# A change to a kernel

A Trainium2 kernel in raw Bass. Each change is traced through the code before it is run; then its result is given, and at the end why.

## The inputs

From the reference program:

~~~python
kernel_name = 'mk_flamingo_gated_d2_seqx_r8_1964a2'
~~~

The reference program's inputs, by name, type and shape:

~~~text
x: float32 [4, 256, 256]
ctx_2048: float32 [4, 256, 256]
g_xattn: float32 [2]
g_ffn: float32 [2]
L0_ffn_w_router: float32 [256, 16]
L0_ffn_we1: float32 [16, 256, 128]
L0_ffn_we3: float32 [16, 256, 128]
L0_ffn_we2: float32 [16, 128, 256]
L0_ffn_ws1: float32 [256, 512]
L0_ffn_ws3: float32 [256, 512]
L0_ffn_ws2: float32 [512, 256]
L1_xattn_wq: float32 [256, 256]
L1_xattn_bq: float32 [256]
L1_xattn_wkv: float32 [512, 256]
L1_xattn_bkv: float32 [512]
L1_xattn_wp: float32 [256, 256]
L1_xattn_bp: float32 [256]
L1_ffn_router_w: float32 [8, 256]
L1_ffn_gate_up_proj: float32 [8, 256, 1024]
L1_ffn_down_proj: float32 [8, 512, 256]
L1_ffn_shared_gate_w: float32 [256, 512]
L1_ffn_shared_up_w: float32 [256, 512]
L1_ffn_shared_down_w: float32 [512, 256]
~~~

## The kernel

This version passes the check below. Parts that the changes do not touch are left out, as marked.

~~~python
from contextlib import ExitStack
import numpy as np
import concourse.bass as bass
from concourse import mybir
ALU = mybir.AluOpType
ACT = mybir.ActivationFunctionType
AX = mybir.AxisListType
F32 = mybir.dt.float32
BF16 = mybir.dt.bfloat16
F16 = mybir.dt.float16
I32 = mybir.dt.int32
U32 = mybir.dt.uint32
F32R = mybir.dt.float32r
P = 128
D = 256
KC = D // P
BANK = 512
NH = 16
DH = D // NH
SPLIT = 4
# ... lines 21 to 26 left out
def program(nc, x, ctx_2048, g_xattn, g_ffn, w_router0, we1, we3, we2, ws1, ws3, ws2,
            wq, bq, wkv, bkv, wp, bp, router1, gate_up, down, sgate, sup, sdown, out):
    B, S, _ = x.shape
    T = B * S
    C = T // P
    CB = S // P
    HC = C // 2
    E0, _, H0 = we1.shape
    E1, _, F2 = gate_up.shape
    I1 = F2 // 2
    HALF = BANK
    NHALF = T // HALF
# ... lines 39 to 41 left out
    U0 = U0S + U0R
    UNITS = U0 + U1S
    U1A = U1S // 2
    TOPK0 = 4
    HP = NH // 2
    VW = NH * (DH + 1) + 32 - (DH + 1)
# ... lines 48 to 55 stand in the diff
        def sb(name, shape, dt=F32, stack=es):
            return stack.enter_context(nc.sbuf_tensor(name, shape, dt))
        def sem(name):
            return es.enter_context(nc.semaphore(name))
        ps = es.enter_context(nc.psum_tensor("ps", [P, 8, BANK], F32))
        xd = nc.dram_tensor("dispatched", [NT * P, D], F32)
        yd = nc.dram_tensor("expert_out", [NT * P, D], F32)
        X = sb("X", [P, C, D])
# ... lines 64 to 66 left out
        QC = sb("QC", [P, C, D], BF16)
        QXT = sb("QXT", [P, KC, T], BF16)
        WQT = sb("WQT", [P, KC, D], BF16)
        WPT = sb("WPT", [P, KC, D], BF16)
        gates = sb("gates", [P, 4])
        tg = sb("tg", [P, 4])
        bq_b = sb("bq_b", [P, D])
        bp_b = sb("bp_b", [P, D])
        swq_b = sb("swq_b", [P, D])
        swp_b = sb("swp_b", [P, D])
        ident = sb("ident", [P, P])
        ident_b = sb("ident_b", [P, P], BF16)
        ident_h = sb("ident_h", [P, P], F16)
        ones = sb("ones", [P, P])
        ones_b = sb("ones_b", [P, P], BF16)
        before = sb("before", [P, P], BF16)
        zero = sb("zero", [P, D])
        rt0 = sb("rt0", [P, KC, E0])
        rt0h = sb("rt0h", [P, KC, E0], F32R)
        rt0l = sb("rt0l", [P, KC, E0], F32R)
# ... lines 87 to 97 left out
        sw = sb("sw", [P, 2, KC])
        rw = sb("rw", [P, 2, KC])
# ... lines 100 to 106 left out
        pr = sb("pr", [P, C, E0])
        lg = sb("lg", [P, C, E0])
        oh = sb("oh", [P, C, E0])
        tw = sb("tw", [P, C, E0])
        red = sb("red", [P, C])
# ... lines 112 to 131 left out
        with ExitStack() as early:
            KT = sb("KT", [P, HP, T], F16, early)
            V = sb("V", [P, C, VW], F32, early)
# ... lines 135 to 155 stand in the diff
            QT = sb("QT", [P, HP, T], F16, early)
            QS = [sb(f"QS{i}", [P, NH, SPLIT, DH], F16, early) for i in range(2)]
            OT = [sb(f"OT{i}", [P, BANK], F32, early) for i in range(2)]
            PT = [sb(f"PT{i}", [P, 2, CB, S], F32, early) for i in range(2)]
        UW = KC * P * 2 + D
        wraw = [sb(f"wraw{i}", [P, UW]) for i in range(2)]
        whi = [sb(f"whi{i}", [P, UW], F32R) for i in range(2)]
# ... lines 163 to 165 left out
        hH = [sb(f"hH{i}", [P, HALF], F32R) for i in range(NHALF)]
        hL = [sb(f"hL{i}", [P, HALF], F32R) for i in range(NHALF)]
# ... lines 168 to 176 left out
        ld = {n: sem("ld_" + n) for n in ("x", "ctx", "gates", "wq", "wp", "wkv", "rt0", "rt1", "bias", "bkv")}
        s_const0 = sem("s_const0")
        s_const = sem("s_const")
        s_const2 = sem("s_const2")
        s_step = sem("s_step")
        s_tanh = sem("s_tanh")
        s_tr = sem("s_tr")
        s_trc = sem("s_trc")
        s_amw = sem("s_amw")
# ... lines 186 to 189 left out
        s_cv = sem("s_cv")
# ... lines 191 to 193 left out
        s_wquant = sem("s_wquant")
        s_swB = sem("s_swB")
        s_swr = sem("s_swr")
# ... lines 197 to 202 stand in the diff
        s_rth = sem("s_rth")
        s_rt1l = sem("s_rt1l")
        s_rtl = sem("s_rtl")
        s_xl = sem("s_xl")
# ... lines 207 to 212 stand in the diff
        s_ktr = sem("s_ktr")
        s_ktc = sem("s_ktc")
        s_wld = [sem(f"s_wld{i}") for i in range(2)]
        s_whi = sem("s_whi")
# ... lines 217 to 222 left out
        s_dn = sem("s_dn")
        s_comb = sem("s_comb")
# ... lines 225 to 261 left out
        s_wg = sem("s_wg")
# ... lines 263 to 273 left out
        s_yst = [sem(f"s_yst{i}") for i in range(2)]
        s_yg = [sem(f"s_yg{i}") for i in range(C)]
        s_last = sem("s_last")
# ... lines 277 to 282 stand in the diff
            return ap[:, :, 0:NH * (DH + 1)].rearrange("p c (h d) -> p c h d", h=NH)[:, :, :, w]
        def tok(ap):
            return ap.rearrange("b (s p) d -> p (b s) d", p=P)
        def split_buf(u):
            return u % 3 if u < U0 else (u - U0) % 2
        def unit_weights(u):
# ... lines 289 to 294 left out
            u -= U0R
            f = slice(u * P, (u + 1) * P)
            return (sgate[:, f], sup[:, f], sdown[f, :])
# ... lines 298 to 311 stand in the diff
                a, b, d = unit_weights(u)
                w = wraw[u % 2]
                sp.dma_start(w[:, 0:KC * P].rearrange("p (c f) -> p c f", c=KC),
                             a.rearrange("(c p) f -> p c f", p=P)).then_inc(s_wld[u % 2], 16)
                sp.dma_start(w[:, KC * P:2 * KC * P].rearrange("p (c f) -> p c f", c=KC),
                             b.rearrange("(c p) f -> p c f", p=P)).then_inc(s_wld[u % 2], 16)
                sp.dma_start(w[:, 2 * KC * P:], d).then_inc(s_wld[u % 2], 16)
            load_unit(0)
# ... lines 320 to 325 stand in the diff
            for u in range(2, U0):
# ... lines 327 to 339 stand in the diff
                load_unit(u)
            for e in range(E1):
                sp.dma_start(WD[:, e], down[e].rearrange("(j p) d -> p j d", p=P)).then_inc(s_wdl, 16)
            def load_tile(i):
                sp.dma_start(xt[i % 2][:], xd[i * P:(i + 1) * P, :]).then_inc(s_xt[i % 2], 16)
            def store_tile(i):
                sp.wait_ge(s_yt, i + 1)
                sp.dma_start(yd[i * P:(i + 1) * P, :], yt[i % 2][:]).then_inc(s_yst[i % 2], 16)
            sp.wait_ge(s_scat, 16 * C)
            load_tile(0)
            load_tile(1)
            for u in range(U0 + 2, UNITS):
                sp.wait_ge(s_whi, u - 1)
                sp.wait_ge(s_wlo, u - 1)
                load_unit(u)
            for i in range(2, NT):
                sp.wait_ge(s_xtr, i - 1)
# ... lines 357 to 360 left out
            for c in range(C):
                sp.wait_ge(s_last, c + 1)
                sp.dma_start(tok(out)[:, c, :], X[:, c, :]).then_inc(s_out, 16)
            sp.wait_ge(s_out, 16 * C)
        @block.gpsimd
        def _(pool):
            for m in (ident, ident_b, ident_h):
                nc.gpsimd.memset(m[:], 0.0).then_inc(s_const0, 1)
            nc.gpsimd.memset(ones[:], 1.0).then_inc(s_const, 1)
            for i, m in enumerate((ident, ident_b, ident_h)):
                pool.wait_ge(s_const0, i + 1)
                nc.gpsimd.affine_select(out=m[:], in_=m[:], compare_op=ALU.not_equal, fill=1.0, base=0,
                                        pattern=[[-1, P]], channel_multiplier=1).then_inc(s_const, 1)
            nc.gpsimd.memset(V[:, :, NH * (DH + 1):], 1.0)
            nc.gpsimd.memset(heads(V[:], slice(DH, DH + 1)), 1.0).then_inc(s_const, 1)
            nc.gpsimd.memset(zero[:], 0.0).then_inc(s_const2, 1)
            nc.gpsimd.memset(ones_b[:], 1.0).then_inc(s_const2, 1)
            nc.gpsimd.memset(MS[:], 0.0).then_inc(s_const2, 1)
            nc.gpsimd.memset(selh[:], 0.0).then_inc(s_const2, 1)
            nc.gpsimd.iota(down_idx[:], pattern=[[-1, E0]], base=E0, channel_multiplier=0,
                           allow_small_or_imprecise_dtypes=True).then_inc(s_const2, 1)
            nc.gpsimd.iota(tile_idx[:], pattern=[[1, NT]], base=0, channel_multiplier=0,
                           allow_small_or_imprecise_dtypes=True).then_inc(s_const2, 1)
            for h in range(2):
                c = slice(h * HC, (h + 1) * HC)
                pool.wait_ge(s_cv, h + 1)
                pool.wait_ge(s_exp2, h + 1)
# ... lines 388 to 397 stand in the diff
            def split_weights(u):
                pool.wait_ge(s_whi, u + 1)
                w = split_buf(u)
                nc.gpsimd.tensor_tensor(wlo[w][:], wraw[u % 2][:], whi[w][:].bitcast(F32),
                                        ALU.subtract).then_inc(s_wlo, 1)
            def low_hidden(u, t):
                pool.wait_ge(s_hh, NHALF * u + t + 1)
                nc.gpsimd.tensor_tensor(hL[t][:], hF[t][:], hH[t][:].bitcast(F32), ALU.subtract).then_inc(s_hl, 1)
            def units(u0, u1):
                for u in range(u0, u1):
                    low_hidden(u, 0)
# ... lines 409 to 416 stand in the diff
                nc.gpsimd.tensor_tensor(W3[:, c, :], W3[:, c, :], bq_b[:], ALU.add).then_inc(s_qbias, 1)
            def query_low(c):
                pool.wait_ge(s_qhi, c + 1)
                qv = W3[:, c, :].rearrange("p (h d) -> p h d", h=NH)
# ... lines 421 to 423 left out
            pool.wait_ge(s_swr, 1)
# ... lines 425 to 455 left out
        def _(act):
            def copy_out(name, k, dst, src_of, dt=F32):
                j = JOB[name] + k
                act.wait_ge(s_tr, j + 1)
                bank = ps[:, 6 + j % 2, :]
                if dt is not F32:
                    bank = bank.bitcast(dt)
                nc.scalar.copy(dst, src_of(bank)).then_inc(s_trc, 1)
            def kc_view(n):
                return lambda b: b[:, 0:KC * n].rearrange("p (k n) -> p k n", k=KC)
            def norm_half(n, chunks):
                act.wait_ge(s_lnst, n)
                for c in chunks:
                    ins = nc.scalar.activation(XN[:, c, :], X[:, c, :], ACT.Identity, bias=nmr[:, c:c + 1],
                                               scale=rstd[:, c:c + 1])
# ... lines 471 to 480 stand in the diff
                    ins = nc.scalar.activation(CV[:, i // KC, (i % KC) * P:(i % KC + 1) * P],
                                               CX[:, i // KC, (i % KC) * P:(i % KC + 1) * P], ACT.Copy,
                                               scale=wrq[:, i:i + 1])
                ins.then_inc(s_cv, 1)
# ... lines 485 to 498 stand in the diff
                for g in (0, 2):
                    ins = nc.scalar.copy(KS[c % 2][:, :, g, :], kv[:, 0:D].rearrange("p (h d) -> p h d", h=NH))
                ins.then_inc(s_khi, 1)
# ... lines 502 to 530 stand in the diff
                        act.wait_ge(s_up, NHALF * u + t + 1)
                        if u:
                            act.wait_ge(s_h, NHALF * (u - 1) + t + 1)
                        nc.scalar.activation(sil[t][:], ps[:, 2 * t, :], ACT.Silu).then_inc(s_sil, 1)
                        act.wait_ge(s_h, NHALF * u + t + 1)
                        if u:
                            act.wait_ge(s_dn, NHALF * (u - 1) + t + 1)
# ... lines 538 to 544 stand in the diff
                    act.wait_ge(s_qtr, c - 1)
                for g in (0, 1):
                    ins = nc.scalar.copy(QS[c % 2][:, :, g, :], W3[:, c, :].rearrange("p (h d) -> p h d", h=NH))
# ... lines 548 to 564 left out
            def row_maxima(b):
                act.wait_ge(s_mtr, b + 1)
                if b:
                    act.wait_ge(s_st, b * HP)
                nc.scalar.copy(MT[:], ps[:, 0, :].bitcast(F16)[:, 0:S]).then_inc(s_mt, 1)
            def sums_out(b, g):
                act.wait_ge(s_pv, b * HP + (g + 1) * HP // 2)
                if b:
                    act.wait_ge(s_ovt, 2 * (b - 1) + g + 1)
                nc.scalar.copy(OT[g][:], ps[:, 6 + g, :]).then_inc(s_ovc, 1)
            def tail(b, part):
                cols = slice(b * S, (b + 1) * S)
                if part == 0:
                    act.wait_ge(s_otr, b + 1)
                    nc.scalar.copy(QXT[:, :, cols], kc_view(S)(ps[:, 7, :].bitcast(BF16))).then_inc(s_ot, 1)
# ... lines 580 to 631 left out
        def _(dve):
            nsteps = [0]
            def step(ins):
                nsteps[0] += 1
                ins.then_inc(s_step, 1)
                dve.wait_ge(s_step, nsteps[0])
            def bc(ap, n):
                return ap.unsqueeze(2).to_broadcast([ap.shape[0], ap.shape[1], n])
# ... lines 640 to 644 left out
            def quant_int8(dst, src, scratch, inv):
                for c in range(src.shape[1]):
                    ins = nc.vector.tensor_scalar(scratch[:, c, :], src[:, c, :], inv[:, c:c + 1], ROUND_INT,
                                                  ALU.mult, ALU.add)
                step(ins)
                step(nc.vector.tensor_scalar(scratch, scratch, ROUND_INT + 127.0, ROUND_INT - 127.0,
                                             ALU.min, ALU.max))
                return nc.vector.tensor_scalar(dst, scratch, ROUND_INT, None, ALU.subtract)
            def int8_scales(s, inv, src):
                step(nc.vector.tensor_reduce(s, src, AX.X, ALU.max, apply_absolute_value=True))
                step(nc.vector.tensor_scalar(s, s, 1.0 / 127.0, 1e-8, ALU.mult, ALU.max))
                step(nc.vector.reciprocal(inv, s))
# ... lines 657 to 672 left out
            def norm_chunks(lo, hi):
                for c in range(lo, hi):
                    ins = nc.vector.tensor_scalar(XN[:, c, :], X[:, c, :], rstd[:, c:c + 1], nmr[:, c:c + 1],
                                                  ALU.mult, ALU.add)
                return ins
            def layernorm(n):
                norm_stats(0, C).then_inc(s_lnst, 1)
# ... lines 680 to 697 stand in the diff
            step(nc.vector.tensor_reduce(m16[:], ps[0:2 * C, 0, 0:P], AX.X, ALU.max))
            nc.vector.tensor_scalar(dg16[:], ident[0:2 * C, 0:2 * C], m16[:], None, ALU.mult).then_inc(s_dg, 1)
            dve.wait_ge(s_amwB, 1)
# ... lines 701 to 704 left out
            dve.wait_ge(ld["x"], 16)
            layernorm(1)
            for h in range(2):
                dve.wait_ge(s_cv, h + 1)
                c = slice(h * HC, (h + 1) * HC)
                power(W2[:, c], CV[:, c]).then_inc(s_exp2, 1)
            j = JOB["router1"]
            dve.wait_ge(s_trc, j + 1)
            nc.vector.tensor_tensor(rt1l[:], ps[:, 6 + j % 2, 0:KC * E1].rearrange("p (k n) -> p k n", k=KC),
                                    rt1h[:].bitcast(F32), ALU.subtract).then_inc(s_rt1l, 1)
# ... lines 715 to 720 left out
            dve.wait_ge(s_tr, JOB["ctx_q"] + 2)
            for h in range(2):
                c = slice(h * HC, (h + 1) * HC)
                step(nc.vector.tensor_tensor(blocks(CV[:, c]), blocks(XN[:, c]), bc(rx[:, h * C:(h + 1) * C], P),
                                             ALU.mult))
                step(power(W2[:, c], CV[:, c]))
# ... lines 727 to 747 stand in the diff
            for c in range(C):
                dve.wait_ge(s_a0mm, c + 1)
# ... lines 750 to 761 left out
            nc.vector.tensor_tensor(rt0l[:], rt0[:], rt0h[:].bitcast(F32), ALU.subtract).then_inc(s_rtl, 1)
            for k in range(4):
                j = JOB["xn2"] + k
                dve.wait_ge(s_trc, j + 1)
                nc.vector.tensor_tensor(XL[:, :, k * 256:(k + 1) * 256],
                                        ps[:, 6 + j % 2, :].rearrange("p (k n) -> p k n", k=KC),
                                        XH[:, :, k * 256:(k + 1) * 256].bitcast(F32), ALU.subtract).then_inc(s_xl, 1)
# ... lines 769 to 775 left out
            def top_four(k):
                if k == 0:
                    dve.wait_ge(s_lexp, 1)
                    dve.wait_ge(s_const2, 6)
                    step(nc.vector.tensor_reduce(red[:], pr[:], AX.X, ALU.add))
                    step(nc.vector.reciprocal(red2[:], red[:]))
                    step(nc.vector.tensor_tensor(pr[:], pr[:], bc(red2[:], E0), ALU.mult))
                    step(nc.vector.tensor_copy(lg[:], pr[:]))
                pick_first(lg[:], E0, red[:])
                step(nc.vector.scalar_tensor_tensor(lg[:], oh[:], -2.0, lg[:], ALU.mult, ALU.add))
                if k == TOPK0 - 1:
                    step(nc.vector.tensor_scalar(oh[:], lg[:], 0.0, None, ALU.is_lt))
                    step(nc.vector.tensor_tensor(tw[:], pr[:], oh[:], ALU.mult))
                    step(nc.vector.tensor_reduce(red[:], tw[:], AX.X, ALU.add))
                    step(nc.vector.reciprocal(red2[:], red[:]))
                    step(nc.vector.tensor_scalar(red2[:], red2[:], TOPK0 / (TOPK0 + 1.0), tg[:, 2:3],
                                                 ALU.mult, ALU.mult))
                    step(nc.vector.tensor_tensor(cw0[:], tw[:], bc(red2[:], E0), ALU.mult))
            def combine(u, t, weight):
                dve.wait_ge(s_dn, NHALF * u + t + 1)
                if u:
                    dve.wait_ge(s_comb, NHALF * (u - 1) + t + 1)
                for i in range(CH):
# ... lines 799 to 805 stand in the diff
                dve.wait_ge(s_sil, NHALF * u + t + 1)
                if u:
                    dve.wait_ge(s_hl, NHALF * (u - 1) + t + 1)
# ... lines 809 to 827 stand in the diff
            def quant_half(h):
                c = slice(h * HC, (h + 1) * HC)
                dve.wait_ge(s_xnA, 3 + h)
                int8_scales(sx[:, c], rx[:, c], XN[:, c])
                quant_int8(QC[:, c], XN[:, c], W3[:, c], rx[:, c]).then_inc(s_x3q, 1)
# ... lines 833 to 837 left out
            dve.wait_ge(s_comb, NHALF * U0)
# ... lines 839 to 843 left out
            def score_max(b, r):
                n = b * SR + r
                c2, q = r // (NH // 4), r % (NH // 4)
                bank = 2 * (r % 2) if b == 0 else 0
                dve.wait_ge(s_smm, n + 1)
                nc.vector.tensor_reduce(mx[:, c2, 4 * q:4 * q + 4].rearrange("p (i two) -> p two i", two=2),
                                        ps[:, bank:bank + 2, :].rearrange("p a (i m) -> p a i m", i=2),
                                        AX.X, ALU.max).then_inc(s_smax, 1)
# ... lines 852 to 872 left out
            def tail(b, part):
# ... lines 874 to 893 left out
                if part == 3:
                    dve.wait_ge(s_x4h, b + 1)
                    cols = slice(b * S, (b + 1) * S)
# ... lines 897 to 997 left out
            for c in range(C):
                dve.wait_ge(s_yg[c], 16)
                dve.wait_ge(s_comb, NHALF * UNITS)
# ... lines 1001 to 1003 left out
        def _(pe):
            def transposes(bank, pieces, idn, dt=F32):
                if dt is not F32:
                    bank = bank.bitcast(dt)
                at = 0
                for src in pieces:
                    rows, cols = src.shape
                    ins = nc.tensor.transpose(bank[0:cols, at:at + rows], src, idn[0:rows, 0:rows])
                    at += rows
                return ins
            def to_bank(name, k, pieces, idn, dt=F32):
                j = JOB[name] + k
                if j >= 2:
                    pe.wait_ge(s_trc, j - 1)
                transposes(ps[:, 6 + j % 2, :], pieces, idn, dt).then_inc(s_tr, 1)
            def chunk_pieces(src, k, n):
                return [src[:, c, i * P:(i + 1) * P] for i in range(KC) for c in range(k * n, (k + 1) * n)]
            def three(o, hi, lo, rhi, rlo, first, last):
                nc.tensor.matmul(o, lo, rhi, start=first, stop=False)
# ... lines 1023 to 1045 stand in the diff
                pe.wait_ge(s_ctxq, k + 1)
                pe.wait_ge(s_rt1l, 1)
# ... lines 1048 to 1080 stand in the diff
                for k in range(KC):
# ... lines 1082 to 1087 stand in the diff
                        ins = three(o[:, n * E:(n + 1) * E], XH[:, k, c * P:(c + 1) * P], XL[:, k, c * P:(c + 1) * P],
                                    rh[:, k, :], rl[:, k, :], k == 0, k == KC - 1)
                return ins
            for k in range(4):
                if k == 0:
                    pe.wait_ge(s_xnD, 2)
                if k == 2:
                    pe.wait_ge(s_xnA, 2)
# ... lines 1096 to 1104 stand in the diff
                    pe.wait_ge(s_h, NHALF * (u - 1) + t + 1)
                cols = slice(t * HALF, (t + 1) * HALF)
                for i in range(2):
                    for k in range(KC):
                        f = slice((i * KC + k) * P, (i * KC + k + 1) * P)
                        ins = three(ps[:, 2 * t + i, :], whi[w][:, f], wlo[w][:, f], XH[:, k, cols], XL[:, k, cols],
                                    k == 0, k == KC - 1)
                ins.then_inc(s_up, 1)
# ... lines 1113 to 1142 stand in the diff
                for c in range(k * HC, (k + 1) * HC):
                    if c >= 2:
                        pe.wait_ge(s_qscale, c - 1)
# ... lines 1146 to 1149 left out
            def queries_turn(c):
# ... lines 1151 to 1155 left out
                transposes(ps[:, head_bank(c), :], head_pieces(QS[c % 2]), ident_h, F16).then_inc(s_qtr, 1)
            def scores(b, r):
                c2, q = r // (NH // 4), r % (NH // 4)
                n = b * SR + r
                bank = 0
                if b == 0:
                    bank = 2 * (r % 2)
# ... lines 1163 to 1278 left out
            def tile_in(i):
# ... lines 1280 to 1282 left out
                bank = ps[:, 4, 0:D]
# ... lines 1284 to 1347 left out
~~~

## The check

Each version is built for the chip and then run in the instruction-level simulator with its race detector on. The run must end, and the outputs must be finite and agree with the reference within bounds. A version can fail by a data race, a semaphore race, a deadlock, NaN or inf, wrong values, a read of memory that it has not written, or a refusal by the build. The simulator fills memory that was never written with NaN and refuses most reads of bytes that still belong to an earlier tile.

## Change 1, to the kernel above

~~~diff
--- before.py
+++ after.py
@@ -48,8 +48,8 @@
     JI = I1 // P
     NT = T // P + E1 - 1
     JOB, n = {}, 0
-    for name, count in (("wq", 1), ("wp", 1), ("wkv", 2), ("ctx", 4), ("router1", 1), ("ctx_q", 2), ("x_q", 2),
-                        ("xn2", 4), ("xn3_q", 2)):
+    for name, count in (("ctx", 4), ("wkv", 2), ("router1", 1), ("ctx_q", 2), ("x_q", 2), ("xn2", 4), ("wq", 1),
+                        ("wp", 1), ("xn3_q", 2)):
         JOB[name] = n
         n += count
     with ExitStack() as es:
@@ -135,21 +135,30 @@
             selh = sb("selh", [P, NH, P], F16, early)
         WD = sb("WD", [P, E1, JI, D])
         with ExitStack() as early:
-            CX = sb("CX", [P, C, D], F32, early)
-            CXT = sb("CXT", [P, KC, T], F32, early)
-            W2 = sb("W2", [P, C, D], F32, early)
-            CV = sb("CV", [P, C, D], F32, early)
-            QCT = sb("QCT", [P, KC, T], BF16, early)
-            wkv_sb = sb("wkv_sb", [P, 2 * KC, D], F32, early)
-            WKVT = sb("WKVT", [P, KC, 2 * D], F32, early)
-            rt1 = sb("rt1", [E1, D], F32, early)
-            bkv_r = sb("bkv_r", [1, 2 * D], F32, early)
-            KS = [sb(f"KS{i}", [P, NH, SPLIT, DH], F16, early) for i in range(2)]
+            with ExitStack() as first:
+                CX = sb("CX", [P, C, D], F32, first)
             wq_sb = sb("wq_sb", [P, KC, D], F32, early)
             wp_sb = sb("wp_sb", [P, KC, D], F32, early)
             wtmp = sb("wtmp", [P, KC, D], F32, early)
             qw = sb("qw", [P, 2, KC, D], BF16, early)
             dgw = sb("dgw", [P, 2, KC, P], F32, early)
+            with ExitStack() as first:
+                W2 = sb("W2", [P, C, D], F32, first)
+                CV = sb("CV", [P, C, D], F32, first)
+                QCT = sb("QCT", [P, KC, T], BF16, first)
+            CXH = sb("CXH", [P, KC, T], F32R, early)
+            CXL = sb("CXL", [P, KC, T], F32R, early)
+            ones_r = sb("ones_r", [1, P], F32R, early)
+            bkvh = sb("bkvh", [1, 2 * D], F32R, early)
+            bkvl = sb("bkvl", [1, 2 * D], F32R, early)
+            CXT = sb("CXT", [P, KC, T], F32, early)
+            wkv_sb = sb("wkv_sb", [P, 2 * KC, D], F32, early)
+            WKVT = sb("WKVT", [P, KC, 2 * D], F32, early)
+            WKH = sb("WKH", [P, KC, 2 * D], F32R, early)
+            WKL = sb("WKL", [P, KC, 2 * D], F32R, early)
+            rt1 = sb("rt1", [E1, D], F32, early)
+            bkv_r = sb("bkv_r", [1, 2 * D], F32, early)
+            KS = [sb(f"KS{i}", [P, NH, SPLIT, DH], F16, early) for i in range(2)]
         WG = sb("WG", [P, E1, KC, F2])
         with ExitStack() as early:
             W3 = sb("W3", [P, C, D], F32, early)
@@ -197,6 +206,7 @@
         s_lnst = sem("s_lnst")
         s_xnA = sem("s_xnA")
         s_xnD = sem("s_xnD")
+        s_ones_r = sem("s_ones_r")
         s_xq = sem("s_xq")
         s_a0mm = sem("s_a0mm")
         s_a0ev = sem("s_a0ev")
@@ -207,6 +217,8 @@
         s_rt = sem("s_rt")
         s_lsub = sem("s_lsub")
         s_lexp = sem("s_lexp")
+        s_kvh = sem("s_kvh")
+        s_kvl = sem("s_kvl")
         s_kvmm = sem("s_kvmm")
         s_khi = sem("s_khi")
         s_kst = sem("s_kst")
@@ -277,6 +289,9 @@
         s_out = sem("s_out")
         HEADS_AT = {1: 3, 2: 4, 3: 5, 6: 6, 7: 7}
         TAIL_AT = {2: 0, 3: 1, 6: 2, 7: 3}
+        spread_bank = 6 + JOB["wq"] % 2
+        def kv_bank(c):
+            return 4 + c if c < 2 else 6
         def head_bank(c):
             return 6 + c % 2 if c < 3 else (7 if c < 6 else 6)
         def heads(ap, w):
@@ -298,14 +313,12 @@
         block = es.enter_context(nc.Block())
         @block.sync
         def _(sp):
-            sp.dma_start(wq_sb[:], wq.rearrange("(c p) k -> p c k", p=P)).then_inc(ld["wq"], 16)
-            sp.dma_start(wp_sb[:], wp.rearrange("(c p) k -> p c k", p=P)).then_inc(ld["wp"], 16)
             sp.dma_start(CX[:], tok(ctx_2048)).then_inc(ld["ctx"], 16)
             sp.dma_start(X[:], tok(x)).then_inc(ld["x"], 16)
+            sp.dma_start(gates[:, 0:2], g_xattn.partition_broadcast(P)).then_inc(ld["gates"], 16)
+            sp.dma_start(gates[:, 2:4], g_ffn.partition_broadcast(P)).then_inc(ld["gates"], 16)
             sp.dma_start(wkv_sb[:], wkv.rearrange("(c p) k -> p c k", p=P)).then_inc(ld["wkv"], 16)
             sp.dma_start(bkv_r[:], bkv.rearrange("(o n) -> o n", o=1)).then_inc(ld["bkv"], 16)
-            sp.dma_start(gates[:, 0:2], g_xattn.partition_broadcast(P)).then_inc(ld["gates"], 16)
-            sp.dma_start(gates[:, 2:4], g_ffn.partition_broadcast(P)).then_inc(ld["gates"], 16)
             sp.dma_start(rt0[:], w_router0.rearrange("(c p) k -> p c k", p=P)).then_inc(ld["rt0"], 16)
             sp.dma_start(rt1[:], router1).then_inc(ld["rt1"], 16)
             def load_unit(u):
@@ -320,6 +333,11 @@
             load_unit(1)
             sp.dma_start(bq_b[:], bq.partition_broadcast(P)).then_inc(ld["bias"], 16)
             sp.dma_start(bp_b[:], bp.partition_broadcast(P)).then_inc(ld["bias"], 16)
+            sp.wait_ge(s_cv, 2)
+            sp.wait_ge(s_tr, JOB["ctx"] + 4)
+            sp.wait_ge(s_amw, 1)
+            sp.dma_start(wq_sb[:], wq.rearrange("(c p) k -> p c k", p=P)).then_inc(ld["wq"], 16)
+            sp.dma_start(wp_sb[:], wp.rearrange("(c p) k -> p c k", p=P)).then_inc(ld["wp"], 16)
             sp.wait_ge(s_const2, 4)
             sp.dma_start(xd.ap().rearrange("(t p) d -> p t d", p=P),
                          zero[:].unsqueeze(1).to_broadcast([P, NT, D])).then_inc(s_zero, 16)
@@ -327,13 +345,13 @@
                 sp.wait_ge(s_whi, u - 1)
                 sp.wait_ge(s_wlo, u - 1)
                 load_unit(u)
-                e = u - 6
-                if 0 <= e < E1:
-                    if e == 0:
-                        sp.wait_ge(s_swB, 1)
-                        sp.wait_ge(s_ktr, C)
-                        sp.wait_ge(s_trc, JOB["wp"] + 1)
-                    sp.dma_start(WG[:, e], gate_up[e].rearrange("(c p) f -> p c f", p=P)).then_inc(s_wg, 16)
+                if u == 16:
+                    sp.wait_ge(s_swB, 1)
+                    sp.wait_ge(s_ktr, C)
+                    sp.wait_ge(s_trc, JOB["wp"] + 1)
+                if u >= 16:
+                    for e in range(2 * (u - 16), 2 * (u - 16) + 2):
+                        sp.dma_start(WG[:, e], gate_up[e].rearrange("(c p) f -> p c f", p=P)).then_inc(s_wg, 16)
             sp.wait_ge(s_ovt, 2 * B)
             sp.wait_ge(s_wlo, U0)
             for u in range(U0, U0 + 2):
@@ -388,10 +406,8 @@
                 nc.gpsimd.tensor_tensor(CV[:, c], CV[:, c], W2[:, c], ALU.add).then_inc(s_cadd, 1)
                 pool.wait_ge(s_cadd, h + 1)
                 nc.gpsimd.tensor_tensor(QC[:, c], CV[:, c], W2[:, c], ALU.subtract).then_inc(s_ctxq, 1)
-            pool.wait_ge(s_const2, 6)
-            nc.gpsimd.affine_select(out=before[:], in_=ones_b[:], compare_op=ALU.is_gt, fill=0.0, base=0,
-                                    pattern=[[1, P]], channel_multiplier=-1).then_inc(s_const2, 1)
-            for n, base in enumerate((0, NH, 64, 64 + NH)):
+            def select_heads(n):
+                base = (0, NH, 64, 64 + NH)[n]
                 pool.wait_ge(s_const2, 7 + n)
                 nc.gpsimd.affine_select(out=selh[:], in_=selh[:], compare_op=ALU.not_equal, fill=1.0, base=-base,
                                         pattern=[[-1, NH], [0, P]], channel_multiplier=1).then_inc(s_const2, 1)
@@ -409,8 +425,16 @@
                     if u + 2 < u1:
                         split_weights(u + 2)
                     low_hidden(u, 1)
+                    if 1 <= u < 5:
+                        select_heads(u - 1)
             split_weights(0)
             split_weights(1)
+            for i, (lo, full, hi) in enumerate(((WKL, WKVT, WKH), (bkvl, bkv_r, bkvh), (CXL, CXT, CXH))):
+                pool.wait_ge(s_kvh, i + 1)
+                nc.gpsimd.tensor_tensor(lo[:], full[:], hi[:].bitcast(F32), ALU.subtract).then_inc(s_kvl, 1)
+            pool.wait_ge(s_const2, 6)
+            nc.gpsimd.affine_select(out=before[:], in_=ones_b[:], compare_op=ALU.is_gt, fill=0.0, base=0,
+                                    pattern=[[1, P]], channel_multiplier=-1).then_inc(s_const2, 1)
             units(0, U0)
             def query_bias(c):
                 pool.wait_ge(s_qscale, c + 1)
@@ -471,10 +495,8 @@
                 ins.then_inc(s_xnA, 1)
             act.wait_ge(ld["gates"], 32)
             nc.scalar.activation(tg[:], gates[:], ACT.Tanh).then_inc(s_tanh, 1)
-            for name, dst in (("wq", WQT), ("wp", WPT)):
-                copy_out(name, 0, dst[:], kc_view(D), BF16)
-            for k in range(2):
-                copy_out("wkv", k, WKVT[:, :, k * 256:(k + 1) * 256], kc_view(256))
+            act.wait_ge(s_const, 1)
+            nc.scalar.copy(ones_r[:], ones[0:1, :]).then_inc(s_ones_r, 1)
             act.wait_ge(s_wrq, 1)
             for h in range(2):
                 for i in range(h * C, (h + 1) * C):
@@ -485,14 +507,29 @@
             norm_half(1, range(HC, C))
             for k in range(4):
                 copy_out("ctx", k, CXT[:, :, k * 256:(k + 1) * 256], kc_view(256))
+            for k in range(2):
+                copy_out("wkv", k, WKVT[:, :, k * 256:(k + 1) * 256], kc_view(256))
             copy_out("router1", 0, rt1h[:], kc_view(E1))
             act.wait_ge(ld["rt0"], 16)
             nc.scalar.copy(rt0h[:], rt0[:]).then_inc(s_rth, 1)
+            def split_weights(u):
+                act.wait_ge(s_wld[u % 2], 48 * (u // 2 + 1))
+                if u >= U0:
+                    act.wait_ge(s_dn, NHALF * (U0 if u < U0 + 2 else u - 1))
+                elif u >= 3:
+                    act.wait_ge(s_dn, NHALF * (u - 2))
+                nc.scalar.copy(whi[split_buf(u)][:], wraw[u % 2][:]).then_inc(s_whi, 1)
+            split_weights(0)
+            split_weights(1)
             for k in range(2):
                 copy_out("ctx_q", k, QCT[:, :, k * 512:(k + 1) * 512], kc_view(512), BF16)
+            act.wait_ge(s_trc, JOB["wkv"] + 2)
+            nc.scalar.copy(WKH[:], WKVT[:]).then_inc(s_kvh, 1)
+            for k in range(2):
+                copy_out("x_q", k, QXT[:, :, k * 512:(k + 1) * 512], kc_view(512), BF16)
             def keys_high(c):
                 act.wait_ge(s_kvmm, c + 1)
-                kv = ps[:, c % 2, :]
+                kv = ps[:, kv_bank(c), :]
                 nc.scalar.copy(heads(V[:, c:c + 1], slice(0, DH))[:, 0], kv[:, D:2 * D].rearrange("p (h d) -> p h d", h=NH))
                 if c >= 2:
                     act.wait_ge(s_ktr, c - 1)
@@ -502,29 +539,30 @@
             def keys_out(c):
                 act.wait_ge(s_ktr, c + 1)
                 nc.scalar.copy(KT[:, :, c * P:(c + 1) * P],
-                               ps[:, 4 + c % 2, :].bitcast(F16).rearrange("p (h n) -> p h n", h=HP))\
+                               ps[:, 7, :].bitcast(F16).rearrange("p (h n) -> p h n", h=HP))\
                     .then_inc(s_ktc, 1)
-            for c in range(C):
-                keys_high(c)
-                if c:
-                    keys_out(c - 1)
-            keys_out(C - 1)
-            for k in range(2):
-                copy_out("x_q", k, QXT[:, :, k * 512:(k + 1) * 512], kc_view(512), BF16)
-            def split_weights(u):
-                act.wait_ge(s_wld[u % 2], 48 * (u // 2 + 1))
-                if u >= U0:
-                    act.wait_ge(s_dn, NHALF * (U0 if u < U0 + 2 else u - 1))
-                elif u >= 3:
-                    act.wait_ge(s_dn, NHALF * (u - 2))
-                nc.scalar.copy(whi[split_buf(u)][:], wraw[u % 2][:]).then_inc(s_whi, 1)
-            split_weights(0)
-            split_weights(1)
+            act.wait_ge(s_a0mm, C)
+            act.wait_ge(ld["bkv"], 16)
+            nc.scalar.copy(bkvh[:], bkv_r[:]).then_inc(s_kvh, 1)
+            act.wait_ge(s_trc, JOB["ctx"] + 4)
+            nc.scalar.copy(CXH[:], CXT[:]).then_inc(s_kvh, 1)
             norm_half(2, range(HC, C))
             for k in range(4):
                 copy_out("xn2", k, XH[:, :, k * 256:(k + 1) * 256], kc_view(256))
-            act.wait_ge(s_lsub, 1)
-            nc.scalar.activation(pr[:], lg[:], ACT.Exp).then_inc(s_lexp, 1)
+            keys_high(0)
+            keys_high(1)
+            def side0(u):
+                if u == 0:
+                    act.wait_ge(s_lsub, 1)
+                    nc.scalar.activation(pr[:], lg[:], ACT.Exp).then_inc(s_lexp, 1)
+                if u < C:
+                    keys_out(u)
+                if u + 2 < C:
+                    keys_high(u + 2)
+                if u == C + 1:
+                    copy_out("wq", 0, WQT[:], kc_view(D), BF16)
+                if u == C + 2:
+                    copy_out("wp", 0, WPT[:], kc_view(D), BF16)
             def units(u0, u1, side=None, split=True):
                 for u in range(u0, u1):
                     for t in range(NHALF):
@@ -538,7 +576,9 @@
                         nc.scalar.copy(hH[t][:], hF[t][:]).then_inc(s_hh, 1)
                         if split and t == 0 and u + 2 < u1:
                             split_weights(u + 2)
-            units(0, U0)
+                    if side:
+                        side(u)
+            units(0, U0, side0)
             def queries_high(c):
                 act.wait_ge(s_qbias, c + 1)
                 if c >= 2:
@@ -680,18 +720,16 @@
                 dve.wait_ge(s_lnst, n)
                 norm_chunks(0, HC).then_inc(s_xnD, 1)
                 dve.wait_ge(s_xnD, n)
-            def int8_weights():
-                dve.wait_ge(ld["wq"], 16)
-                dve.wait_ge(ld["wp"], 16)
-                for i, w in enumerate((wq_sb, wp_sb)):
-                    int8_scales(sw[:, i, :], rw[:, i, :], w[:])
-                    quant_int8(qw[:, i], w[:], wtmp[:], rw[:, i, :]).then_inc(s_wquant, 1)
-                    for c in range(KC):
-                        ins = nc.vector.tensor_scalar(dgw[:, i, c, :], ident[:], sw[:, i, c:c + 1], None, ALU.mult)
-                    ins.then_inc(s_wquant, 1)
-                    dve.wait_ge(s_wquant, 2 * i + 2)
+            def int8_weights(i):
+                dve.wait_ge(ld[("wq", "wp")[i]], 16)
+                w = (wq_sb, wp_sb)[i]
+                int8_scales(sw[:, i, :], rw[:, i, :], w[:])
+                quant_int8(qw[:, i], w[:], wtmp[:], rw[:, i, :]).then_inc(s_wquant, 1)
+                for c in range(KC):
+                    ins = nc.vector.tensor_scalar(dgw[:, i, c, :], ident[:], sw[:, i, c:c + 1], None, ALU.mult)
+                ins.then_inc(s_wquant, 1)
+                dve.wait_ge(s_wquant, 2 * i + 2)
             dve.wait_ge(s_const, 5)
-            int8_weights()
             dve.wait_ge(ld["ctx"], 16)
             nc.vector.tensor_reduce(amw[:], blocks(CX[:]), AX.X, ALU.max, apply_absolute_value=True).then_inc(s_amw, 1)
             dve.wait_ge(s_amwT, 1)
@@ -727,21 +765,15 @@
                 step(nc.vector.tensor_tensor(CV[:, c], CV[:, c], W2[:, c], ALU.add))
                 nc.vector.tensor_tensor(QC[:, c], CV[:, c], W2[:, c], ALU.subtract).then_inc(s_xq, 1)
             dve.wait_ge(s_tanh, 1)
-            dve.wait_ge(s_swB, 1)
-            dve.wait_ge(ld["bias"], 32)
-            nc.vector.tensor_scalar(swq_b[:], ps[:, 2, 0:D], DH ** -0.5, None, ALU.mult)
-            nc.vector.tensor_scalar(swp_b[:], ps[:, 2, D:2 * D], tg[:, 1:2], None, ALU.mult)
-            nc.vector.tensor_scalar(bq_b[:], bq_b[:], DH ** -0.5, None, ALU.mult)
-            nc.vector.tensor_scalar(bp_b[:], bp_b[:], tg[:, 1:2], None, ALU.mult).then_inc(s_swr, 1)
             step(nc.vector.tensor_scalar(sx[:], sx[:], 1.0 / FP8_MAX, tg[:, 0:1], ALU.mult, ALU.mult))
             for c2 in range(CB):
                 sxv = sx[:].rearrange("p (b c k) -> p b c k", c=CB, k=KC)[:, :, c2, :]
                 ins = nc.vector.tensor_tensor(coef8[:, :, c2], wdeq[:].rearrange("p (b n k) -> p b n k", n=2, k=KC),
                                               sxv.unsqueeze(2).to_broadcast([P, B, 2, KC]), ALU.mult)
             step(ins)
-            for c in range(C):
+            def keys_low(c):
                 dve.wait_ge(s_khi, c + 1)
-                kv = ps[:, c % 2, 0:D].rearrange("p (h d) -> p h d", h=NH)
+                kv = ps[:, kv_bank(c), 0:D].rearrange("p (h d) -> p h d", h=NH)
                 for g in (1, 3):
                     ins = nc.vector.tensor_tensor(KS[c % 2][:, :, g, :], kv, KS[c % 2][:, :, 0, :], ALU.subtract)
                 ins.then_inc(s_kst, 1)
@@ -799,7 +831,7 @@
                     c = t * CH + i
                     col = i * D
                     ins = nc.vector.scalar_tensor_tensor(
-                        X[:, c, :], ps[:, 4 + 2 * t + col // BANK, col % BANK:col % BANK + D],
+                        X[:, c, :], ps[:, 4 + col // BANK, col % BANK:col % BANK + D],
                         weight(c), X[:, c, :], ALU.mult, ALU.add)
                 ins.then_inc(s_comb, 1)
             def hidden(u, t):
@@ -809,19 +841,38 @@
                 nc.vector.tensor_tensor(hF[t][:], sil[t][:], ps[:, 2 * t + 1, :], ALU.mult).then_inc(s_h, 1)
             def weight0(u):
                 return (lambda c: cs0[:]) if u < U0S else (lambda c: cw0[:, c, u - U0S:u - U0S + 1])
-            dve.wait_ge(s_rt, 1)
-            lps = ps[:, 0, 0:C * E0].rearrange("p (c e) -> p c e", e=E0)
-            step(nc.vector.tensor_reduce(red[:], lps, AX.X, ALU.max))
-            nc.vector.tensor_tensor(lg[:], lps, bc(red[:], E0), ALU.subtract).then_inc(s_lsub, 1)
+            def int8_spread():
+                dve.wait_ge(s_swB, 1)
+                dve.wait_ge(ld["bias"], 32)
+                bank = spread_bank
+                nc.vector.tensor_scalar(swq_b[:], ps[:, bank, 0:D], DH ** -0.5, None, ALU.mult)
+                nc.vector.tensor_scalar(swp_b[:], ps[:, bank, D:2 * D], tg[:, 1:2], None, ALU.mult)
+                nc.vector.tensor_scalar(bq_b[:], bq_b[:], DH ** -0.5, None, ALU.mult)
+                nc.vector.tensor_scalar(bp_b[:], bp_b[:], tg[:, 1:2], None, ALU.mult).then_inc(s_swr, 1)
+            def side0(u):
+                if u < TOPK0:
+                    top_four(u)
+                if u + 2 < C:
+                    keys_low(u + 2)
+                if u in (C, C + 1):
+                    int8_weights(u - C)
+                if u == C + 3:
+                    int8_spread()
+            keys_low(0)
+            keys_low(1)
             step(nc.vector.tensor_scalar(cs0[:], tg[:, 2:3], 1.0 / (TOPK0 + 1.0), None, ALU.mult))
             for u in range(U0):
                 hidden(u, 0)
                 if u:
                     combine(u - 1, 1, weight0(u - 1))
+                else:
+                    dve.wait_ge(s_rt, 1)
+                    lps = ps[:, 6, 0:C * E0].rearrange("p (c e) -> p c e", e=E0)
+                    step(nc.vector.tensor_reduce(red[:], lps, AX.X, ALU.max))
+                    nc.vector.tensor_tensor(lg[:], lps, bc(red[:], E0), ALU.subtract).then_inc(s_lsub, 1)
                 hidden(u, 1)
                 combine(u, 0, weight0(u))
-                if u < TOPK0:
-                    top_four(u)
+                side0(u)
             dve.wait_ge(s_comb, NHALF * U0 - 1)
             norm_stats(0, HC).then_inc(s_lnst, 1)
             combine(U0 - 1, 1, weight0(U0 - 1))
@@ -1023,23 +1074,15 @@
                 nc.tensor.matmul(o, hi, rlo, start=False, stop=False)
                 return nc.tensor.matmul(o, hi, rhi, start=False, stop=last)
             pe.wait_ge(s_const, 5)
-            for i, name in enumerate(("wq", "wp")):
-                pe.wait_ge(s_wquant, 2 * i + 2)
-                to_bank(name, 0, chunk_pieces(qw[:, i], 0, KC), ident_b, BF16)
-            for i in range(2):
-                for c in range(KC):
-                    ins = nc.tensor.matmul(ps[:, 2, (2 * i + c) * P:(2 * i + c + 1) * P], ones[:], dgw[:, i, c, :],
-                                           start=True, stop=True)
-            ins.then_inc(s_swB, 1)
             pe.wait_ge(s_amw, 1)
             nc.tensor.transpose(ps[0:2 * C, 0, 0:P], amw[:], ident[:]).then_inc(s_amwT, 1)
             pe.wait_ge(s_dg, 1)
             nc.tensor.matmul(ps[:, 1, 0:2 * C], ones[0:2 * C, :], dg16[:], start=True, stop=True).then_inc(s_amwB, 1)
+            for k in range(4):
+                to_bank("ctx", k, chunk_pieces(CX, k, 2), ident)
             pe.wait_ge(ld["wkv"], 16)
             for k in range(2):
                 to_bank("wkv", k, chunk_pieces(wkv_sb, k, 2), ident)
-            for k in range(4):
-                to_bank("ctx", k, chunk_pieces(CX, k, 2), ident)
             pe.wait_ge(ld["rt1"], 16)
             to_bank("router1", 0, [rt1[:, i * P:(i + 1) * P] for i in range(KC)], ident)
             for k in range(2):
@@ -1048,33 +1091,26 @@
                 to_bank("ctx_q", k, chunk_pieces(QC, k, 4), ident_b, BF16)
             def head_pieces(t):
                 return [t[:, 2 * h:2 * h + 2].rearrange("p h g d -> p (h g d)") for h in range(HP)]
+            def keys_values(c):
+                if c >= 3:
+                    pe.wait_ge(s_kst, c)
+                o = ps[:, kv_bank(c), :]
+                cols = slice(c * P, (c + 1) * P)
+                nc.tensor.matmul(o, ones_r[:], bkvl[:], start=True, stop=False)
+                nc.tensor.matmul(o, ones_r[:], bkvh[:], start=False, stop=False)
+                for k in range(KC):
+                    ins = three(o, CXH[:, k, cols], CXL[:, k, cols], WKH[:, k, :], WKL[:, k, :], False, k == KC - 1)
+                ins.then_inc(s_kvmm, 1)
             def keys_out(c):
                 pe.wait_ge(s_kst, c + 1)
-                if c >= 2:
-                    pe.wait_ge(s_ktc, c - 1)
-                transposes(ps[:, 4 + c % 2, :], head_pieces(KS[c % 2]), ident_h, F16).then_inc(s_ktr, 1)
-            pe.wait_ge(ld["bkv"], 16)
-            pe.wait_ge(s_trc, JOB["ctx"] + 4)
+                if c:
+                    pe.wait_ge(s_ktc, c)
+                transposes(ps[:, 7, :], head_pieces(KS[c % 2]), ident_h, F16).then_inc(s_ktr, 1)
+            for k in range(2):
+                pe.wait_ge(s_xq, k + 1)
+                to_bank("x_q", k, chunk_pieces(QC, k, 4), ident_b, BF16)
+            pe.wait_ge(s_trc, JOB["x_q"] + 2)
             pe.wait_ge(s_wrq, 1)
-            for c in range(C):
-                if c >= 2:
-                    pe.wait_ge(s_kst, c - 1)
-                o = ps[:, c % 2, :]
-                nc.tensor.matmul(o, ones[0:1, :], bkv_r[:], start=True, stop=False)
-                for k in range(KC):
-                    ins = nc.tensor.matmul(o, CXT[:, k, c * P:(c + 1) * P], WKVT[:, k, :],
-                                           start=False, stop=(k == KC - 1))
-                ins.then_inc(s_kvmm, 1)
-                if c == 1:
-                    for k in range(2):
-                        pe.wait_ge(s_xq, k + 1)
-                        to_bank("x_q", k, chunk_pieces(QC, k, 4), ident_b, BF16)
-                if c:
-                    keys_out(c - 1)
-            keys_out(C - 1)
-            pe.wait_ge(s_trc, JOB["x_q"] + 2)
-            pe.wait_ge(s_kst, C)
-            pe.wait_ge(s_swr, 1)
             for c in range(C):
                 if c >= 4:
                     pe.wait_ge(s_a0ev, c - 3)
@@ -1082,6 +1118,10 @@
                     ins = nc.tensor.matmul(ps[:, c % 4, k * D:(k + 1) * D], QXT[:, k, c * P:(c + 1) * P],
                                            QCT[:, k, (c // CB) * S:(c // CB + 1) * S], start=True, stop=True)
                 ins.then_inc(s_a0mm, 1)
+            pe.wait_ge(s_ones_r, 1)
+            pe.wait_ge(s_kvl, 3)
+            keys_values(0)
+            keys_values(1)
             def router(o, chunks, rh, rl, E):
                 for n, c in enumerate(chunks):
                     for k in range(KC):
@@ -1096,9 +1136,6 @@
                 if k >= 2:
                     pe.wait_ge(s_xl, k - 1)
                 to_bank("xn2", k, chunk_pieces(XN, k, 2), ident)
-            pe.wait_ge(s_rtl, 1)
-            pe.wait_ge(s_xl, 4)
-            router(ps[:, 0, :], range(C), rt0h, rt0l, E0).then_inc(s_rt, 1)
             def up(u, t):
                 w = split_buf(u)
                 if u:
@@ -1113,30 +1150,58 @@
             def down_unit(u, t):
                 w = split_buf(u)
                 pe.wait_ge(s_hl, NHALF * u + t + 1)
-                if u:
-                    pe.wait_ge(s_comb, NHALF * (u - 1) + t + 1)
+                if u or t:
+                    pe.wait_ge(s_comb, NHALF * u + t)
+                else:
+                    pe.wait_ge(s_kst, 2)
                 wd = slice(2 * KC * P, UW)
                 for i in range(CH):
                     col = i * D
                     f = slice(i * P, (i + 1) * P)
-                    ins = three(ps[:, 4 + 2 * t + col // BANK, col % BANK:col % BANK + D], hH[t][:, f], hL[t][:, f],
+                    ins = three(ps[:, 4 + col // BANK, col % BANK:col % BANK + D], hH[t][:, f], hL[t][:, f],
                                 whi[w][:, wd], wlo[w][:, wd], True, True)
                 ins.then_inc(s_dn, 1)
-            def units(u0, u1):
+            def side0(u):
+                if u == 0:
+                    pe.wait_ge(s_lsub, 1)
+                if u < C:
+                    keys_out(u)
+                if u + 2 < C:
+                    keys_values(u + 2)
+                if u == C + 1:
+                    pe.wait_ge(s_ktc, C)
+                    pe.wait_ge(s_wquant, 2)
+                    to_bank("wq", 0, chunk_pieces(qw[:, 0], 0, KC), ident_b, BF16)
+                if u == C + 2:
+                    pe.wait_ge(s_wquant, 4)
+                    to_bank("wp", 0, chunk_pieces(qw[:, 1], 0, KC), ident_b, BF16)
+                    pe.wait_ge(s_trc, JOB["wq"] + 1)
+                    for i in range(2):
+                        for c in range(KC):
+                            ins = nc.tensor.matmul(ps[:, spread_bank, (2 * i + c) * P:(2 * i + c + 1) * P], ones[:],
+                                                   dgw[:, i, c, :], start=True, stop=True)
+                    ins.then_inc(s_swB, 1)
+            def units(u0, u1, side=None):
                 for u in range(u0, u1):
                     pe.wait_ge(s_wlo, u + 1)
                     up(u, 0)
                     if u > u0:
                         down_unit(u - 1, 1)
+                    elif u == 0:
+                        pe.wait_ge(s_rtl, 1)
+                        router(ps[:, 6, :], range(C), rt0h, rt0l, E0).then_inc(s_rt, 1)
                     up(u, 1)
+                    if side:
+                        side(u)
                     down_unit(u, 0)
                 down_unit(u1 - 1, 1)
-            pe.wait_ge(s_lsub, 1)
-            units(0, U0)
+            pe.wait_ge(s_xl, 4)
+            units(0, U0, side0)
             def rows(h):
                 return slice(64 * (h % 2), 64 * (h % 2) + 64)
             SR = CB * NH // 4
             def queries(k):
+                pe.wait_ge(s_swr, 1)
                 pe.wait_ge(s_x3q, k + 1)
                 to_bank("xn3_q", k, chunk_pieces(QC, k, 4), ident_b, BF16)
                 pe.wait_ge(s_trc, JOB["xn3_q"] + k + 1)
~~~

### Trace

1. The diff in order, with T=1024, C=8, KC=2, P=128, D=256.
 - JOB is renumbered: ctx 0-3, wkv 4-5, router1 6, ctx_q 7-8, x_q 9-10, xn2 11-14, wq 15, wp 16, xn3_q 17-18.
 - SBUF: `CX` shares space with `wq_sb`, `wp_sb`, `wtmp` and `qw`. `W2`, `CV` and `QCT` share space with `CXH`, `CXL`, `ones_r`, `bkvh` and `bkvl`. `WKH` and `WKL` are new.
 - Semaphores `s_ones_r`, `s_kvh` and `s_kvl` are new. `kv_bank` gives 4, 5, then 6; `spread_bank` is 7.
 - SP: the wq/wp loads move later; `WG` loads go two per unit from u=16.
 - Pool: the `selh` selects move into units 1-4; three low-part subtractions are added.
 - ACT: `ones_r` copy, reordered copy_outs, high parts, and `side0`.
 - DVE: `int8_weights`, `int8_spread` and `keys_low` move into `side0`; combine reads banks 4-5 only.
 - PE: keys use split F32R operands, the router uses bank 6, and down writes banks 4-5 for both t.

2. Does `wq_sb` land on a live `CX`? `CX` is 8192 B. `wq_sb`, `wp_sb`, `wtmp` and `qw` are 2048 B each and cover it; `dgw` lies beyond. `CX` is read by DVE (`amw`), ACT (`CV`) and PE (ctx transposes). SP waits `s_amw` 1, `s_cv` 2 and `s_tr` JOB["ctx"]+4 = 4 before the loads. DVE writes `wtmp` and `qw` only after `ld["wq"]`. Closed.

3. Job order. PE issues ctx, wkv, router1, ctx_q, x_q, xn2, wq, wp. ACT copies in the same order. The counts match the new numbers.

4. Is the space outside the region touched? Old first region: 61 KiB. New: 10 KiB (wq_sb to dgw), CXH and CXL 16 KiB, ones_r 0.5, bkvh and bkvl 4, CXT 8, wkv_sb 4, WKVT 4, WKH and WKL 8, rt1 1, bkv_r 2, KS 4, which makes 61.5 KiB. `WG` takes 64*F2 bytes from the same base, and `wraw`, placed behind it, is already loaded while this region is live. The kernel above needs WG of at least 61 KiB, and `JI = I1 // P` suggests F2 in steps of 256, so WG is 64 KiB or more. 61.5 fits.

5. The second shared region, offsets from its base: `W2` 0-8191, `CV` 8192-16383, `QCT` 16384-20479 (KC*T*2 = 4096 B). After `first` closes: `CXH` 0-8191, `CXL` 8192-16383, `ones_r` 16384-16895 (P*4 = 512 B), `bkvh` 16896-18943, `bkvl` 18944-20991. So the three small tensors lie on `QCT`, and bkvl's last 512 B go past it, before `CXT`.
 - `bkvh`: written after `act.wait_ge(s_a0mm, C)`, when PE has finished reading `QCT`. `bkvl` follows `s_kvh` 2. Both close.
 - `CXH`, `CXL`: written after that same wait. The last `W2`/`CV` users feed `s_xq`, which precedes the x_q transposes and the a0 matmuls. Closed.
 - `ones_r`: `act.wait_ge(s_const, 1)` and `nc.scalar.copy(ones_r[:], ones[0:1, :]).then_inc(s_ones_r, 1)` run before the `s_wrq` wait, hence before `CV` and `QCT` are filled. No `s_a0mm` wait stands before it.

6. What happens to `ones_r` between write and read? ACT later runs `copy_out("ctx_q", k, QCT[:, :, k * 512:(k + 1) * 512], ...)`. For k=0 this writes, on every partition, bytes 0-1023 of QCT's first KC row, so partition 0 bytes 16384-17407. All 512 B of `ones_r` are replaced by `QCT[0, 0, 0:256]`. Only one instruction writes `ones_r`, and no printed line writes it again. PE then waits `s_ones_r` 1, long satisfied, and `s_kvl` 3, and runs `nc.tensor.matmul(o, ones_r[:], bkvl[:], start=True, stop=False)` and the same with `bkvh`. Element m of the supposed ones is a pair of bf16 values; the odd one, QCT[0,0,2m+1], supplies the upper half of the fp32 word. These are quantised context values, finite, and in general not 1.

7. Does it surface as a race? The `ones_r` copy precedes the CV activations on ACT, whose queue is strict FIFO by the Trainium skill's PSUM page. Those activations raise `s_cv`; Pool waits it, raises `s_ctxq`; PE waits that before the ctx_q transposes; ACT waits `s_tr` before writing QCT. PE's later reads follow `s_trc` JOB["x_q"]+2, which is after both QCT copies. The accesses are ordered, and PE reads the later write. The bytes were written, so they are not NaN either. Only a checker tied to tensor names would refuse them.

8. Effect: K and V should each receive 1*bkv per token. They receive QCT[0,0,2m+1]*bkv, the same wrong factor pattern over m in every chunk c. With nonzero `bkv` that changes both keys and values by an unbounded multiple of the bias. The input generator is not printed; an all-zero bias would hide it.

9. PSUM. Router in bank 6: xn2 jobs 12 and 14 used bank 6 and `s_xl` 4 is waited. keys_values(2) in bank 6 at u=0 follows `s_lsub`. For c=3..7 it waits `s_kst` c, so the previous bank-6 contents have been read. keys_out(0) in bank 7 follows xn2 job 13, covered by `s_xl` 4; later ones wait `s_ktc` c. down_unit(0,0) overwrites banks 4-5 after `s_kst` 2. down(u,0) waits `s_comb` 2u and down(u,1) waits 2u+1, matching the DVE order. Job 15 (bank 7) waits `s_ktc` 8. The spread matmul in bank 7 waits `s_trc` 16; job 17 waits `s_swr`. Clean.

10. Deadlock at u=0: DVE hidden(0,0), waits `s_rt`; PE has issued the router after up(0,0); `s_lsub` frees PE side0, and `s_kst` 1 and 2 came before the loop. Middle, u=4: keys_out(4) needs `s_kst` 5 from DVE side0(2) and `s_ktc` 4 from ACT side0(3); keys_values(6) needs `s_kst` 6 from DVE side0(3). All earlier. u=9: `s_wquant` 2 from DVE side0(8); u=10: 4 from side0(9). SP's u=16 wait on `s_swB` refers to PE unit 10, whose loads are issued. No cycle.

11. Pool: `before` raises `s_const2` from 6 to 7, and selects at u=1..4 wait 7..10. The reader's wait for `selh` is left out.

12. Weighing: synchronisation, banks and space hold where printed. `ones_r` overlaid on `QCT` is certain on every schedule: it is written once, early, then overwritten before its first read. The forecast is finite but wrong keys and values, with a zero bias as the main way to escape and a refusal over tensor ownership the lesser alternative.

Verdict before the run: it gives wrong values (chance of passing: 14 in 100).

### Result

The version read memory that it had not written, or went out of bounds.

~~~text
RuntimeError: Attempt to read data for sbuf tensor ones_r (id: 96) accessed memory that's potentially conflicting with
  - QCT (line 57, 
~~~

## Trying a fix

Steps 5 and 6 found this fault: the cut message names the read of `ones_r` against `QCT`, whose ctx_q copy lands after the only write of `ones_r`. The tensor needs bytes of its own, from that write to the last `keys_values`. A place before `W2` gives them; a later copy would need a new wait.

~~~diff
--- before.py
+++ after.py
@@ -143,4 +143,5 @@
             qw = sb("qw", [P, 2, KC, D], BF16, early)
             dgw = sb("dgw", [P, 2, KC, P], F32, early)
+            ones_r = sb("ones_r", [1, P], F32R, early)
             with ExitStack() as first:
                 W2 = sb("W2", [P, C, D], F32, first)
@@ -149,5 +150,4 @@
             CXH = sb("CXH", [P, KC, T], F32R, early)
             CXL = sb("CXL", [P, KC, T], F32R, early)
-            ones_r = sb("ones_r", [1, P], F32R, early)
             bkvh = sb("bkvh", [1, 2 * D], F32R, early)
             bkvl = sb("bkvl", [1, 2 * D], F32R, early)
~~~

`ones_r` now lies behind `dgw`, past the 8192 B of `CX`, and nothing shares its 512 B until `WG`, whose loads wait for `s_ktr` C. `CXH` and `CXL` cover `W2` and `CV` exactly; `bkvh` and `bkvl` cover `QCT`, all written after `s_a0mm` C. The total stays 61.5 KiB. The stop came at the first key matmul, so a later fault in the interleaved units could still show; the traced waits make that the smaller risk. Chance of passing: 84 in 100.

The patched version passed the check.

The run confirms that the overlap is gone and that the whole schedule passes; the patched version was not run on a chip. The patch cures the fault, adds no wait and gives up nothing. "a later copy would need a new wait" is false: a copy beside that of `bkvh`, behind the existing `act.wait_ge(s_a0mm, C)`, would be another place to mend.

## Why change 1 failed

The deciding rule is printed in the check: most reads of bytes that still belong to an earlier tile are refused. Before the change, the bias matmul read `ones[0:1, :]`, a tensor declared outside the shared regions, so no later tenant could take its bytes.

A chip would be harmed (not run). By the code, the bias matmul would multiply `bkv` by bits of quantised context instead of ones, which is harmless only if the bias is zero.

The trace in hindsight. Steps 5 and 6 found the overlay, the early write and the `QCT` write before the first read, with offsets that recount correctly. Step 7 stopped short. Its sentence "Only a checker tied to tensor names would refuse them." did not lead on to the point that this check ties bytes to their tile, as its printed text says.

Step 12 then ranked that refusal as "the lesser alternative" below wrong values, although the read comes before any output can be compared. The wrong factor of step 8 describes what an unchecked run would compute, not the first failure. Its word "unbounded" is too strong, since the factor comes from context scaled and rounded to a limited range, as the later factor `1.0 / FP8_MAX` suggests. Step 12 was also wrong to name a zero bias as the main way to escape: the read of `ones_r` is refused whatever `bkv` holds.

Step 4 also used "64*F2 bytes" for `WG`, which takes E1 as 8. The patched version, which also adds up to 61.5 KiB there, shows no fault from it.

To carry over. When a change overlays new buffers on a released region, set each one's byte range and first write against the last read and the last write of the old tenant on those bytes. A constant filled before the old tenant writes over it is lost, and this simulator refuses most later reads of it as another tensor's bytes before any value is compared.
